# A change to a kernel

A Trainium2 kernel in raw Bass. Each change is traced through the code before it is run; then its result is given, and at the end why.

## The inputs

From the reference program:

~~~python
kernel_name = 'mk_adaln_d1_jaxref_r8_39fba8'
_drawn_inputs = setup_inputs
def setup_inputs(seed: int=0):
    np.random.seed(seed)
    _w = jnp.asarray
    def _L0_attn_setup():
        import jax, jax.numpy as jnp
        import numpy as np
        N_HEADS = 16
        def _alibi_causal_mask(T, n_heads, dtype):
            slopes = (1.0 / jnp.power(2.0, jnp.arange(1, n_heads + 1, dtype=dtype)))[:, None, None]
            idx = jnp.arange(T)
            rel = (idx[None, :] - idx[:, None]).astype(dtype)
            alibi = jnp.tril(rel)
            causal = jnp.where(idx[None, :] > idx[:, None], -jnp.inf, 0.0).astype(dtype)
            return (alibi + causal)[None, :, :] * slopes
        key = jax.random.key(seed)
        ks = jax.random.split(key, 5)
        B, T, C = (2, 256, 128)
        scale = 0.02
        return {'x': jax.random.normal(ks[0], (B, T, C), dtype=jnp.float32), 'W_attn': jax.random.normal(ks[1], (C, 3 * C), dtype=jnp.float32) * scale, 'b_attn': jax.random.normal(ks[2], (3 * C,), dtype=jnp.float32) * scale, 'W_proj': jax.random.normal(ks[3], (C, C), dtype=jnp.float32) * scale, 'b_proj': jax.random.normal(ks[4], (C,), dtype=jnp.float32) * scale}
    _L0_attn_in = _L0_attn_setup()
    def _L0_ffn_setup():
        import jax, jax.numpy as jnp
        import numpy as np
        B, S, D, F_DIM, E, TOPK = (2, 128, 128, 512, 8, 2)
        key = jax.random.key(seed)
        k0, k1, k2, k3 = jax.random.split(key, 4)
        hidden_states = jax.random.normal(k0, (B, S, D), dtype=jnp.float32)
        router_w = jax.random.normal(k1, (E, D), dtype=jnp.float32) * 0.02
        w1 = jax.random.normal(k2, (E, F_DIM, D), dtype=jnp.float32) * 0.02
        w2 = jax.random.normal(k3, (E, D, F_DIM), dtype=jnp.float32) * 0.02
        expert_scale = jnp.ones((E,), dtype=jnp.float32)
        return {'hidden_states': hidden_states, 'router_w': router_w, 'w1': w1, 'w2': w2, 'expert_scale': expert_scale}
    _L0_ffn_in = _L0_ffn_setup()
    _L0_c = _w((lambda *s: np.random.randn(*s).astype(np.float32) * 0.05)(1, 128))
    _L0_wmod = _w((lambda *s: np.random.randn(*s).astype(np.float32) * 0.05)(128, 6 * 128) * 128 ** (-0.5))
    _d = {'L0_attn_x': _L0_attn_in['x'], 'L0_attn_W_attn': _L0_attn_in['W_attn'], 'L0_attn_b_attn': _L0_attn_in['b_attn'], 'L0_attn_W_proj': _L0_attn_in['W_proj'], 'L0_attn_b_proj': _L0_attn_in['b_proj'], 'L0_ffn_router_w': _L0_ffn_in['router_w'], 'L0_ffn_w1': _L0_ffn_in['w1'], 'L0_ffn_w2': _L0_ffn_in['w2'], 'L0_ffn_expert_scale': _L0_ffn_in['expert_scale'], 'L0_c': _L0_c, 'L0_wmod': _L0_wmod}
    _x0 = _d['L0_attn_x']
    _d['L0_attn_x'] = jax.random.normal(jax.random.fold_in(jax.random.key(seed), 1), (1, 2048, 128), dtype=_x0.dtype)
    del _x0
    return _d
def setup_inputs(seed=0):
    import zlib
    import numpy as np
    out = dict(_drawn_inputs(seed))
    spreads = {'L0_ffn_expert_scale': (1.0, 0.6)}
    factors = {'L0_attn_W_attn': 8.0,
     'L0_attn_b_attn': 8.0,
     'L0_attn_W_proj': 8.0,
     'L0_attn_b_proj': 8.0,
     'L0_ffn_router_w': 7.208,
     'L0_ffn_w1': 6.346,
     'L0_ffn_w2': 6.311,
     'L0_c': 5.332,
     'L0_wmod': 5.65}
    for name, (base, spread) in spreads.items():
        noise = np.random.default_rng([zlib.crc32(name.encode()), seed]).standard_normal(out[name].shape)
        drawn = base * np.exp(spread * noise) if base else spread * noise
        out[name] = jnp.asarray(drawn.astype(out[name].dtype))
    for name, factor in factors.items():
        out[name] = (out[name] * factor).astype(out[name].dtype)
    return out
~~~

## The kernel

This version passes the check below. Parts that the changes do not touch are left out, as marked.

~~~python
from contextlib import ExitStack
import numpy as np
import concourse.bass as bass
from concourse import mybir
T, C, H, D = 2048, 128, 16, 8
P = 128
NT = T // P
CW = 512
NC_ = T // CW
TPC = CW // P
HG = 4
G = H // HG
E, F, TOPK = 8, 512, 2
FC = F // P
EPS = 1e-5
BIG = -1e30
PAIR = 3 * D
ALIBI0 = 3 * PAIR
# ... lines 19 to 28 stand in the diff
SECTION = 4
RING1, RING2 = 4, 3
# ... lines 31 to 37 stand in the diff
    return (r + 1) * P if c == j else CW
def vector_work(k):
# ... lines 40 to 46 stand in the diff
    k, rows_ = 0 if first else LEAD, []
    done2 = done1 = 0
    for p in range(NSTEP):
        row = []
        for hh in range(HG):
            x = PASS2_END[p] + hh * PASS2[p] // HG
            for (x0, y0), (x1, y1) in zip(knots, knots[1:]):
                if x0 <= x <= x1:
                    want = y0 + (y1 - y0) * (x - x0) / (x1 - x0)
            while k < NTASK + LEAD and vector_work(k + 1) <= want:
                k += 1
            if p == NSTEP - 1 and hh == HG - 1:
                k = NTASK + LEAD
            row.append(k)
        rows_.append(row)
    return rows_
PLAN = {first: plan(first) for first in (True, False)}
# ... lines 64 to 70 stand in the diff
            continue
        else:
            steps = [q for q in range(NSTEP) if PLAN[first][q][-1] >= end + SETTLE]
            if not steps:
                continue
            at = steps[0]
# ... lines 77 to 87 stand in the diff
    e.sem_inc(s, -n)
class Own:
    def __init__(self, e, s):
        self.e, self.s, self.n = e, s, 0
    def inc(self, ins):
        self.n += 1
        ins.then_inc(self.s, 1)
        return self.n
    def wait(self, n=None):
        self.e.wait_ge(self.s, self.n if n is None else n)
    def reset(self):
        self.wait()
        self.e.sem_inc(self.s, -self.n)
        self.n = 0
def build(nc, a):
    fp32, bf16 = mybir.dt.float32, mybir.dt.bfloat16
    ALU, ACT, AX = mybir.AluOpType, mybir.ActivationFunctionType, mybir.AxisListType
    ds = bass.ds
    with ExitStack() as ctx:
        def sb(name, shape, dt=fp32):
            return ctx.enter_context(nc.sbuf_tensor(name, shape, dt))
        def sem(name):
            return ctx.enter_context(nc.semaphore(name))
        x_sb = sb("x_sb", [P, NT, C])
        ident = sb("ident_sb", [P, P])
        mask = sb("mask_sb", [P, CW])
        wqkv = sb("wqkv", [P, 3 * C])
        bqk = sb("bqk", [P, 2])
        bv_bc = sb("bv_bc", [P, C])
        wproj = sb("wproj_sb", [P, G, C])
        ccol = sb("ccol", [P, 1])
        wmod = sb("wmod", [P, 6 * C])
# ... lines 120 to 126 left out
        gsgn = sb("gsgn", [P, 2, C])
        gabs = sb("gabs", [P, 2, C])
        gate = sb("gate", [P, 2, C])
# ... lines 130 to 133 left out
        xn = sb("xn", [P, NT, C])
        hT = sb("hT", [P, T])
        q32 = sb("q32", [P, 2, CW])
        res = sb("res", [P, 2, CW])
        pieces = sb("pieces", [P, 2, 2, 3, CW], bf16)
        v_all = xn
        v_cur = sb("v_cur", [P, NT, HG, 32])
        q_aug = sb("q_aug", [P, 2 * HG * T], bf16)
        k_aug = sb("k_aug", [P, 2 * HG * T], bf16)
        w1T = q_aug[:, 0:HG * T].bitcast(fp32)
        w2T = k_aug[:, 0:HG * T].bitcast(fp32).rearrange("p (n c) -> p n c", c=C)
        part = sb("part", [P, 2, TPC * HG, NC_])
        junk = sb("junk", [P, RING1, CW], bf16)
        nmax = sb("nmax", [P, 2, TPC, HG])
# ... lines 148 to 153 stand in the diff
        yT = sb("yT", [P, 2, CW])
        yB = sb("yB", [P, 2, CW // 32, 32])
        yN = sb("yN", [P, 2, CW // 32, 32])
        rl = sb("rl", [P, 2, CW // 32])
        yn = sb("yn", [P, G * T])
        lmax = sb("lmax", [P, NT])
        lraw = sb("lraw", [P, NT, E])
        lg = sb("lg", [P, NT, E])
        pr = sb("pr", [P, NT, E])
# ... lines 163 to 170 left out
        hs = probs
        accO = sb("accO", [P, TPC, C])
        b1 = ctx.enter_context(nc.psum_tensor("b1", [P, RING1, CW], fp32))
        b2 = ctx.enter_context(nc.psum_tensor("b2", [P, RING2, CW], fp32))
        pv = ctx.enter_context(nc.psum_tensor("pv", [P, CW], fp32))
        q_dram = nc.dram_tensor("q_scratch", (3, P, 3, T), bf16, kind="Internal").ap()
        k_dram = nc.dram_tensor("k_scratch", (P, 3, T), bf16, kind="Internal").ap()
        x_in = [sem(f"x_in{c}") for c in range(NC_)]
        c_in, wmod_in, w_in, mask_in, late_in = sem("c_in"), sem("wmod_in"), sem("w_in"), sem("mask_in"), sem("late_in")
        modc_s, bqk_s, gate_ps = sem("modc_s"), sem("bqk_s"), sem("gate_ps")
        pad_set, pads_set = sem("pad_set"), sem("pads_set")
        dve_s, act_s, pool_s = sem("dve_self"), sem("act_self"), sem("pool_self")
        dve_g, pool_g = sem("dve_group"), sem("pool_group")
        rB_s, rT_s = sem("rB_s"), sem("rT_s")
        silu_c, silbc_s, mod_ps, mod_s, gate_s = sem("silu_c"), sem("silbc_s"), sem("mod_ps"), sem("mod_s"), sem("gate_s")
        var_s, rstd_s, xn_s, xT_ps, hT_s = sem("var_s"), sem("rstd_s"), sem("xn_s"), sem("xT_ps"), sem("hT_s")
        qk_ps, v_ps, q32_s, qk_used, v_s, piece_s = sem("qk_ps"), sem("v_ps"), sem("q32_s"), sem("qk_used"), sem("v_s"), sem("piece_s")
        piece_out = [sem(f"piece_out{c}") for c in range(NC_)]
        aug0_in = [sem(f"aug0_in{c}") for c in range(NC_)]
# ... lines 190 to 196 stand in the diff
        wp_s, w2_s = sem("wp_s"), sem("w2_s")
        pj_ps, x2_s = sem("pj_ps"), sem("x2_s")
        lraw_s = sem("lraw_s")
        lg_ps, lg_s, pe_s, d_s, ed_s = sem("lg_ps"), sem("lg_s"), sem("pe_s"), sem("d_s"), sem("ed_s")
        up_ready, hs_ready, y_ready, y_free = (sem(n) for n in ("up_ready", "hs_ready", "y_ready", "y_free"))
        out_s, stored = sem("out_s"), sem("stored")
        x_v = a["x"].rearrange("(n p) c -> p n c", p=P)
        o_v = a["out"].rearrange("(n p) c -> p n c", p=P)
        qa4 = q_aug[:, :].rearrange("r (b h t) -> r b h t", b=2, h=HG)
        ka4 = k_aug[:, :].rearrange("r (b h t) -> r b h t", b=2, h=HG)
        block = ctx.enter_context(nc.Block())
        def load_stack(e, g, buf, c0, c1, done):
            t0, t1 = c0 * CW, c1 * CW
            for i in range(3):
                src = q_dram[i].rearrange("(h d) j t -> h (d j) t", d=D)
                e.dma_start(qa4[PAIR * i:PAIR * (i + 1), ds(buf, 1), :, t0:t1].rearrange("r b h t -> r (b h) t"),
                            src[ds(g * HG, HG), :, t0:t1].rearrange("h r t -> r h t")).then_inc(done, 16)
                src = k_dram.rearrange("(h d) j t -> h (d j) t", d=D)
                e.dma_start(ka4[PAIR * i:PAIR * (i + 1), ds(buf, 1), :, t0:t1].rearrange("r b h t -> r (b h) t"),
                            src[ds(g * HG, HG), :, t0:t1].rearrange("h r t -> r h t")).then_inc(done, 16)
        def load_alibi(e, g, buf, done):
            for k, aug in enumerate((qa4, ka4)):
                e.dma_start(aug[ALIBI0:ALIBI0 + 4, ds(buf, 1), :, :].rearrange("r b h t -> r (b h) t"),
                            a["alibi"][k].rearrange("r h t -> r h t")[:, ds(g * HG, HG), :]).then_inc(done, 16)
        @block.sync
        def _(sp):
            for c in range(NC_):
                sp.dma_start(x_sb[:, TPC * c:TPC * (c + 1), :], x_v[:, TPC * c:TPC * (c + 1), :]).then_inc(x_in[c], 16)
            def constant_rows(k):
                sp.wait_ge(pad_set, 2 * k + 2)
                load_alibi(sp, k, k, const_in[k])
                sp.dma_start(ka4[MAX0:MAX0 + 3, k, :, :], a["ones3"]).then_inc(const_in[k], 16)
# ... lines 229 to 238 left out
            def group(g, first, last):
                for p in range(-1, NSTEP):
# ... lines 241 to 247 left out
                    for u in turns(p, first, last):
# ... lines 249 to 252 left out
                        for i in range(3):
                            dst = qa4[MAX0 + i:MAX0 + i + 1, ds(buf, 1), :, t0:t0 + CW]
                            sp.dma_start(dst.rearrange("r b h t -> r (b h) t"),
                                         rows[HG * i:HG * (i + 1), u % 2, :]).then_inc(rows_in[u % 2], 16)
            constant_rows(1)
            for dst, src in ((rwT[:, :], a["rwT"]), (tri8[:, :, :], a["tri8"]), (scale_bc[:, :], a["scale"].to_broadcast([P, E]))):
# ... lines 259 to 271 left out
        def _(pe):
            mm = nc.tensor.matmul
            pe.wait_ge(wmod_in, 16)
            pe.wait_ge(silu_c, 1)
            for n, m in enumerate((0, 1, 3, 4)):
                last = mm(b1[:, 3, n:n + 1], wmod[:, m * C:(m + 1) * C], sil[:, :], start=True, stop=True)
            last.then_inc(mod_ps, 1)
            pe.wait_ge(w_in, 4 * 16)
# ... lines 280 to 283 left out
            for c in range(NC_):
# ... lines 285 to 287 left out
                turn_tokens(c, b2[:, c % 2, :], xT_ps)
                pe.wait_ge(hT_s, c + 1)
                for n in range(2):
                    if c:
                        pe.wait_ge(q32_s, 2 * (c - 1) + n + 1)
                    mm(b1[:, n, :], wqkv[:, n * C:(n + 1) * C], hT[:, c * CW:(c + 1) * CW], start=True, stop=True).then_inc(qk_ps, 1)
                if c:
                    pe.wait_ge(v_s, c)
                for i in range(TPC):
                    t = (TPC * c + i) * P
                    last = mm(b1[:, 2, i * C:(i + 1) * C], hT[:, t:t + P], wqkv[:, 2 * C:3 * C], start=True, stop=True)
                last.then_inc(v_ps, 1)
                if c == 0:
                    pe.wait_ge(silbc_s, 1)
                    pe.wait_ge(modc_s, 1)
                    for n, m in enumerate((2, 5)):
# ... lines 304 to 309 stand in the diff
            pe.sem_inc(yT_pe, 1)
            def banks(c):
                return (b1[:, 0, :], b1[:, 1, :], b1[:, 2, :]) if c < NC_ - 1 else (pv[:, :], b2[:, 2, :], pv[:, :])
            def project(c):
                pe.wait_ge(yn_s, NC_ * (G - 1) + c + 1)
                pe.wait_ge(wp_s, 1)
                if 0 < c < NC_ - 1:
                    pe.wait_ge(x2_s, c)
                for i in range(TPC):
                    t = (TPC * c + i) * P
                    for g in range(G):
                        last = mm(banks(c)[0][:, i * C:(i + 1) * C], yn[:, g * T + t:g * T + t + P], wproj[:, g, :], start=(g == 0), stop=(g == G - 1))
# ... lines 322 to 327 left out
            def logits(c):
                pe.wait_ge(hT_s, NC_ + c + 1)
                pe.wait_ge(late_in, 5 * 16)
                if 0 < c < NC_ - 1:
                    pe.wait_ge(lraw_s, c)
                for i in range(TPC):
                    t = (TPC * c + i) * P
                    last = mm(banks(c)[2][:, i * E:(i + 1) * E], hT[:, t:t + P], rwT[:, :], start=True, stop=True)
                last.then_inc(lg_ps, 1)
            def group(g, first, last):
                cur = 0 if first else 1 if last else pe.snap(g % 2)
                nxt = 1 if first else None if last else pe.snap(1 - cur)
# ... lines 340 to 347 stand in the diff
                    return aug[0:n, ds(buf, 1), hh, t:t + w].rearrange("r b t -> r (b t)")
                def pass1(upto):
                    while at[0] < upto:
# ... lines 351 to 357 stand in the diff
                        if k == NTASK:
                            take(pe, aug_in, (6 if first else 8) * 16)
                            if first:
                                pe.wait_ge(const_in[1], 3 * 16)
                        n_task[0] += 1
                        pe.wait_ge(s1_free, n_task[0])
                        w = (r + 1) * P if c == j else CW
                        mm(b1[:, k % RING1, 0:w], stack(qa4, ROWS1, off, hh, j * CW + r * P, P), stack(ka4, ROWS1, off, hh, c * CW, w),
                           start=True, stop=True).then_inc(s1_ready, 1)
                        at[0] += 1
                def turn(u):
                    take(pe, nmp_s, 1)
                    slot = len(freed) % RING2
                    wait_slot()
                    out = b2[0:3 * HG, slot, 0:CW // 2].bitcast(bf16)
                    for i in range(TPC):
                        last_ = nc.tensor.transpose(out[:, i * P:(i + 1) * P], nmp[:, u % 2, i, :, :], identb[:, :])
                    last_.then_inc(s2_ready, 1)
                    freed.append(None)
                def wait_slot():
                    k = len(freed) - RING2
                    if k >= 0:
                        if freed[k] is None:
                            k += 1
                        pe.wait_ge(*freed[k])
# ... lines 383 to 409 stand in the diff
                        if p == min(PROJECT):
                            assert at[0] == NTASK
                            pe.wait_ge(s1_free, n_task[0] + RING1)
                        for way, do in ((PROJECT, project), (TURN, turn_late), (LOGITS, logits)):
# ... lines 414 to 435 stand in the diff
                        if not (first or last):
                            part_.enter_context(pe.Fori(0, 1))
# ... lines 438 to 445 stand in the diff
            with pe.Fori(1, G - 1) as g:
                group(g, False, False)
                pe.sem_inc(aug_free, 1)
            group(G - 1, False, True)
            pe.wait_ge(late_in, 5 * 16)
            pe.wait_ge(w2_s, 8)
            pe.wait_ge(lraw_s, NC_ - 1)
            pe.sem_inc(hs_ready, RING1)
            pe.sem_inc(y_free, 2)
            def chunk(t0, first):
                def down(e):
                    pe.wait_ge(hs_ready, RING1 + FC * (e + 1))
                    pe.wait_ge(y_free, e + 1)
                    for i in range(TPC):
                        for f in range(FC):
                            last = mm(b2[:, e % 2, i * C:(i + 1) * C], hs[:, e % 2, f, i * P:(i + 1) * P], w2T[:, e * FC + f, :],
                                      start=(f == 0), stop=(f == FC - 1))
                    last.then_inc(y_ready, 1)
                for e in range(E):
                    if first and e in LAST_WAY:
                        {"project": project, "turn": turn_late, "logits": logits}[LAST_WAY[e]](NC_ - 1)
                    for f in range(FC):
                        n = e * FC + f
                        pe.wait_ge(hs_ready, n + 1)
                        mm(b1[:, n % RING1, :], w1T[:, n * P:(n + 1) * P], hT[:, ds(t0, CW)], start=True, stop=True).then_inc(up_ready, 1)
# ... lines 471 to 473 left out
                pe.sem_inc(hs_ready, -E * FC)
                pe.sem_inc(y_free, -E)
# ... lines 476 to 479 left out
        def _(dve):
# ... lines 481 to 493 left out
            def scale_tokens(c):
                norms.append(c)
# ... lines 496 to 506 left out
            dve.wait_ge(w_in, 4 * 16)
# ... lines 508 to 510 left out
            def gates():
                dve.wait_ge(gate_ps, 1)
                g_ps = b1[:, 3, 0:2 * C].rearrange("p (a c) -> p a c", a=2)
                own.inc(nc.vector.tensor_scalar(gsgn[:, :, :], g_ps, 0.0, 2.0, ALU.is_ge, ALU.mult))
# ... lines 515 to 521 left out
            for c in range(NC_):
# ... lines 523 to 530 left out
                nc.vector.tensor_tensor(v_all[:, TPC * c:TPC * (c + 1), :], b1[:, 2, :].rearrange("p (b c) -> p b c", b=TPC),
                                        bv_bc[:, None, :].to_broadcast([P, TPC, C]), ALU.add).then_inc(v_s, 1)
# ... lines 533 to 539 left out
                k = j % 2
                mine.inc(nc.vector.transpose(yB[:, k, :, :].rearrange("p b q -> p (b q)"), yT[:, k, :]))
                mine.wait()
                nc.vector.reciprocal(rl[:, k, :], yB[:, k, :, D]).then_inc(rl_s, 1)
            def norm_b(j):
                take(dve, rB_s, 1)
                k = j % 2
                nc.vector.transpose(yB[:, k, :, :].rearrange("p b q -> p (b q)"), yN[:, k, :, :].rearrange("p b q -> p (b q)")).then_inc(rT_s, 1)
            mine = Own(dve, dve_g)
            def group(first, last):
# ... lines 550 to 556 stand in the diff
                                norm_b(j)
                    upto = PLAN[first][p][-1] if p >= 0 else 0
                    if last:
                        upto = min(upto, NTASK)
                        for way, do in ((PROJECT, residual), (LOGITS, keep_logits), (ROUTE, lambda part_: route(0, part_))):
                            if p in way:
                                do(way[p])
                    while at < upto:
                        k = at % NTASK
                        j, c, r, hh = TASKS[k]
                        n_task += 1
                        dve.wait_ge(s1_ready, n_task)
                        dst = part[:, j % 2, r * HG + hh, c:c + 1]
                        if c == j:
                            w = (r + 1) * P
                            nc.vector.tensor_tensor_reduce(out=junk[:, k % RING1, 0:w], in0=b1[:, k % RING1, 0:w], in1=mask[:, CW - w:CW],
                                                           scale=1.0, scalar=3 * BIG, op0=ALU.add, op1=ALU.max,
                                                           accum_out=dst).then_inc(s1_free, 1)
# ... lines 575 to 581 stand in the diff
                                                    negate=True).then_inc(nmax_s, 1)
                dve.sem_inc(s1_ready, -n_task)
                mine.reset()
            V = nc.vector
            def step(ins):
                own.inc(ins)
                own.wait()
            def residual(c):
                dve.wait_ge(pj_ps, c + 1)
                xc = x_sb[:, TPC * c:TPC * (c + 1), :]
                o = (pv[:, :] if c == NC_ - 1 else b1[:, 0, :]).rearrange("p (b c) -> p b c", b=TPC)
# ... lines 593 to 596 left out
            def keep_logits(c):
                dve.wait_ge(lg_ps, c + 1)
                o = (pv if c == NC_ - 1 else b1[:, 2, :])[:, 0:TPC * E].rearrange("p (n e) -> p n e", e=E)
                V.tensor_copy(lraw[:, TPC * c:TPC * (c + 1), :], o).then_inc(lraw_s, 1)
            def route(k, part):
# ... lines 602 to 604 left out
                if part == 0:
                    dve.wait_ge(lraw_s, 2 * (k + 1))
                    step(V.tensor_reduce(lmax[:, n], lraw[:, n, :], AX.X, ALU.max))
                    V.tensor_tensor(lg[:, n, :], lraw[:, n, :], lmax[:, n].unsqueeze(2).to_broadcast(wide), ALU.subtract).then_inc(lg_s, 1)
                if part == 1:
# ... lines 610 to 612 left out
                    step(V.tensor_tensor(pr[:, n, :], pr[:, n, :], psm[:, n].unsqueeze(2).to_broadcast(wide), ALU.mult))
                    each = [P, NH, E, E]
                    mine_e = pr[:, n, :].unsqueeze(3).to_broadcast(each)
                    other_e = pr[:, n, :].unsqueeze(2).to_broadcast(each)
                    own.inc(V.tensor_tensor(gt[:, n, :, :], other_e, mine_e, ALU.is_gt))
                    step(V.tensor_tensor(eq[:, n, :, :], other_e, mine_e, ALU.is_equal))
                    step(V.tensor_tensor(eq[:, n, :, :], eq[:, n, :, :], tri8[:, None, :, :].to_broadcast(each), ALU.mult))
# ... lines 620 to 622 left out
                        step(V.tensor_scalar(hot[:, b, n, :], rank[:, n, :], float(b), None, ALU.is_equal))
                        step(V.tensor_tensor(lg[:, n, :], hot[:, b, n, :], pr[:, n, :], ALU.mult))
                        step(V.tensor_reduce(ptop[:, b, n], lg[:, n, :], AX.X, ALU.add))
                    V.tensor_tensor(wtop[:, 0, n], ptop[:, 1, n], ptop[:, 0, n], ALU.subtract).then_inc(d_s, 1)
                if part == 2:
                    dve.wait_ge(ed_s, k + 1)
                    step(V.tensor_scalar(psm[:, n], wtop[:, 1, n], 1.0, None, ALU.add))
                    step(V.reciprocal(wtop[:, 0, n], psm[:, n]))
                    step(V.tensor_tensor(wtop[:, 1, n], wtop[:, 1, n], wtop[:, 0, n], ALU.mult))
                    for b in range(TOPK):
# ... lines 633 to 639 stand in the diff
            group(False, True)
            norm_a(3)
            norm_b(3)
            mine.reset()
            cf = comb[:, :, :].rearrange("p n e -> p (n e)")
            xf = x_sb[:, :, :].rearrange("p n c -> p (n c)")
            def chunk(n0, t0, first):
                for e in range(E):
                    if first and e == 1:
                        residual(NC_ - 1)
# ... lines 650 to 652 left out
                    for i in range(TPC):
                        y, w = b2[:, e % 2, i * C:(i + 1) * C], cf[:, ds(n0 + (i * E + e), 1)]
                        if e == 1:
                            last = V.tensor_scalar(accO[:, i, :], y, w, None, ALU.mult)
                        else:
                            acc = accO[:, i, :] if e % 2 else xf[:, ds(t0 + i * C, C)]
                            last = V.scalar_tensor_tensor(acc, y, w, acc, ALU.mult, ALU.add)
# ... lines 660 to 662 left out
                dve.sem_inc(y_ready, -E)
                mine.inc(V.memset(tick[:, 0:1], 0.0))
                mine.wait()
                V.tensor_tensor(xf[:, ds(t0, CW)], xf[:, ds(t0, CW)], accO[:, :, :].rearrange("p b c -> p (b c)"), ALU.add).then_inc(out_s, 1)
                mine.inc(V.memset(tick[:, 2:3], 0.0))
                mine.reset()
            chunk(0, 0, True)
            route(1, 2)
            with dve.Fori(1, NC_) as c:
                chunk(dve.snap(c * (TPC * E)), dve.snap(c * CW), False)
        @block.scalar
# ... lines 674 to 680 stand in the diff
            nc.scalar.activation(sil[:, :], ccol[:, :], ACT.Silu).then_inc(silu_c, 1)
            own = Own(act, act_s)
            def features(c, k):
                act.wait_ge(xT_ps, NC_ * k + c + 1)
                turned_ = b2[:, c % 2, :] if k == 0 else b1[:, 1, :] if c < NC_ - 1 else b2[:, 2, :]
                nc.scalar.activation(hT[:, c * CW:(c + 1) * CW], turned_, ACT.Identity,
                                     bias=modc[:, 2 * k:2 * k + 1], scale=modc[:, 2 * k + 1:2 * k + 2]).then_inc(hT_s, 1)
            act.wait_ge(modc_s, 1)
            act.wait_ge(bqk_s, 1)
# ... lines 690 to 701 left out
            def route_exp(k, b):
                n = slice(2 * TPC * k, 2 * TPC * (k + 1))
                if b == 0:
                    act.wait_ge(lg_s, k + 1)
                    nc.scalar.activation(pr[:, n, :], lg[:, n, :], ACT.Exp).then_inc(pe_s, 1)
                else:
                    act.wait_ge(d_s, k + 1)
                    nc.scalar.activation(wtop[:, 1, n], wtop[:, 0, n], ACT.Exp).then_inc(ed_s, 1)
            def group(first, last):
                n2 = 0
                def turned(u, n2):
                    act.wait_ge(s2_ready, n2)
                    nc.scalar.activation(rows[:, u % 2, :], b2[0:3 * HG, (n2 - 1) % RING2, 0:CW // 2].bitcast(bf16), ACT.Copy).then_inc(rows_s, 1)
                for u in turns(-1, first, last):
                    n2 += 1
# ... lines 717 to 736 stand in the diff
                    if last and p in TURN:
                        features(TURN[p], 1)
                    if last and p in ROUTE_EXP:
                        route_exp(0, ROUTE_EXP[p])
                    if p in START[1:]:
                        j = START.index(p) - 1
                        act.wait_ge(pv_done, p)
                        nc.scalar.activation(yT[:, j % 2, :], pv[:, :], ACT.Copy).then_inc(yT_dve, 1)
                        nc.scalar.activation(tick[:, 8 + j:9 + j], ident[:, 0:1], ACT.Copy).then_inc(yT_pe, 1)
                act.sem_inc(s2_ready, -n2)
                act.sem_inc(pv_done, -NSTEP)
# ... lines 748 to 751 left out
            def chunk(first):
# ... lines 753 to 760 left out
                act.sem_inc(up_ready, -E * FC)
# ... lines 762 to 765 left out
        def _(pool):
            own = Own(pool, pool_s)
            u32 = mybir.dt.uint32
            half = HG * T
            def clear_pads(k):
                pool.wait_ge(rstd_s, norms[0])
                own.wait()
                for aug in (q_aug, k_aug):
                    nc.gpsimd.memset(aug[PAD0:ROWS2, k * half:(k + 1) * half].bitcast(u32), 0).then_inc(pad_set, 1)
# ... lines 775 to 784 left out
            deviation(0)
            clear_pads(0)
            deviation(1)
            own.inc(nc.gpsimd.memset(v_cur[:, :, :, :], 0.0))
            own.wait()
            own.inc(nc.gpsimd.memset(v_cur[:, :, :, D:2 * D], 1.0))
            pool.wait_ge(w_in, 4 * 16)
            own.inc(nc.gpsimd.tensor_copy(identb[:, :], ident[:, :]))
            deviation(2)
# ... lines 794 to 800 stand in the diff
                b = slice(TPC * q, TPC * (q + 1))
                src = v_all[:, b, ds(g * HG * D, HG * D)].rearrange("p b (h d) -> p b h d", d=D)
                nc.gpsimd.tensor_copy(v_cur[:, b, :, 0:D], src).then_inc(v_ready, 1)
            for q in range(3):
                pool.wait_ge(v_s, q + 1)
                values(q, 0)
            pool.wait_ge(v_s, NC_)
            mine = Own(pool, pool_g)
            def cut_maxima(u):
                take(pool, nmax_s, 1)
                k = u % 2
                mine.inc(nc.gpsimd.tensor_copy(nmp[:, k, :, 0, :], nmax[:, k, :, :]))
                mine.wait()
                mine.inc(nc.gpsimd.tensor_tensor(nres[:, k, :, :], nmax[:, k, :, :], nmp[:, k, :, 0, :], ALU.subtract))
                mine.wait()
                mine.inc(nc.gpsimd.tensor_copy(nmp[:, k, :, 1, :], nres[:, k, :, :]))
                mine.wait()
                nc.gpsimd.tensor_tensor(nmp[:, k, :, 2, :], nres[:, k, :, :], nmp[:, k, :, 1, :], ALU.subtract).then_inc(nmp_s, 1)
            def spread(j):
                take(pool, rl_s, 1)
                k = j % 2
                nc.gpsimd.tensor_copy(yN[:, k, :, :], rl[:, k, :].unsqueeze(2).to_broadcast([P, CW // 32, 32])).then_inc(rB_s, 1)
            def normal(j, g):
                take(pool, rT_s, 1)
                k = j % 2
# ... lines 826 to 832 stand in the diff
                        values(3, g)
                    for u in turns(p, first, last):
# ... lines 835 to 853 stand in the diff
                            if not last:
                                values(q, g + 1)
                    if last and START[3] + 2 <= p < START[3] + 10:
                        k = p - START[3] - 2
                        if k == 0:
# ... lines 859 to 865 stand in the diff
                group(g, False, False)
            group(G - 1, False, True)
            spread(3)
            normal(3, G - 1)
            deviation(NC_ - 1)
def kernel(L0_attn_x, L0_attn_W_attn, L0_attn_b_attn, L0_attn_W_proj, L0_attn_b_proj, L0_ffn_router_w, L0_ffn_w1, L0_ffn_w2,
           L0_ffn_expert_scale, L0_c, L0_wmod):
    import ml_dtypes
    import concourse.bacc as bacc
    from concourse.bass_utils import run_bass_kernel_spmd
    f32 = np.float32
    cont = np.ascontiguousarray
    wproj = np.zeros((HG, 32, G, C), f32)
    wproj[:, 0:D] = np.asarray(L0_attn_W_proj).reshape(G, HG, D, C).transpose(1, 2, 0, 3)
    wproj[0, D, 0] = np.asarray(L0_attn_b_proj)
    slope = (2.0 ** -np.arange(1, H + 1)).astype(f32)[:, None]
    t = np.arange(T)
    one = np.ones((H, T), f32)
    alibi = np.stack([np.stack([-P * slope * (t // P), one, -slope * (t % P), one]),
                      np.stack([one, P * slope * (t // P), one, slope * (t % P)])]).astype(ml_dtypes.bfloat16)
    q, k = np.arange(P)[:, None], np.arange(P)[None, :]
    mask = np.zeros((P, CW), f32)
    mask[:, CW - P:] = np.where(k > q, BIG, 0.0)
    ee = np.arange(E)
    arrays = {
        "x": cont(np.asarray(L0_attn_x).reshape(T, C)),
        "wqkv": cont(L0_attn_W_attn),
        "bqk": cont(np.asarray(L0_attn_b_attn)[:2 * C].reshape(2, C).T),
        "bv": cont(np.asarray(L0_attn_b_attn)[2 * C:].reshape(1, C)),
        "wproj": wproj.reshape(P, G, C),
        "rwT": cont(np.asarray(L0_ffn_router_w).T),
        "w1T": cont(np.asarray(L0_ffn_w1).transpose(2, 0, 1).reshape(C, E * F)),
        "w2T": cont(np.asarray(L0_ffn_w2).reshape(E, C, FC, P).transpose(3, 0, 2, 1).reshape(P, E * FC, C)),
        "scale": cont(np.asarray(L0_ffn_expert_scale).reshape(1, E)),
        "ccol": cont(np.asarray(L0_c).reshape(C, 1)),
# ... lines 901 to 906 stand in the diff
    }
    nc = bacc.Bacc("TRN2", target_bir_lowering=False, num_devices=1)
    aps = {n: nc.dram_tensor(f"in_{n}", v.shape, mybir.dt.from_np(v.dtype), kind="ExternalInput").ap() for n, v in arrays.items()}
    aps["out"] = nc.dram_tensor("out_0", (T, C), mybir.dt.float32, kind="ExternalOutput").ap()
    build(nc, aps)
    r = run_bass_kernel_spmd(nc, [{f"in_{n}": v for n, v in arrays.items()}], core_ids=[0])
    return np.asarray(r.results[0]["out_0"]).reshape(1, T, C)
~~~

## The check

Each version is built for the chip and then run in the instruction-level simulator with its race detector on. The run must end, and the outputs must be finite and agree with the reference within bounds. A version can fail by a data race, a semaphore race, a deadlock, NaN or inf, wrong values, a read of memory that it has not written, or a refusal by the build. The simulator fills memory that was never written with NaN and refuses most reads of bytes that still belong to an earlier tile.

## Change 1, to the kernel above

~~~diff
--- before.py
+++ after.py
@@ -19,10 +19,11 @@
 MAX0 = 93
 ROWS1, ROWS2 = MAX0, MAX0 + 3
 PAD0 = 64
-STEPS = [(j, sb) for j in range(NC_) for sb in range(TPC * (j + 1))]
-START = [0, 4, 12, 24, 40]
+STEPS = [(j, kbs) for j in range(NC_) for kbs in [[kb] for kb in range(TPC * j)] + [[TPC * j], [TPC * j + 1, TPC * j + 3], [TPC * j + 2]]]
 NSTEP = len(STEPS)
+START = [[s[0] for s in STEPS].index(j) for j in range(NC_)] + [NSTEP]
 TASKS = [(j, c, r, hh) for j in range(NC_) for c in range(j + 1) for r in range(TPC) for hh in range(HG)]
+TSTART = [TPC * HG * j * (j + 1) // 2 for j in range(NC_ + 1)]
 NTASK = len(TASKS)
 LEAD = 88
 SETTLE = 8
@@ -31,7 +32,7 @@
 def width(j, sb):
     return CW - P * max(0, sb - TPC * j)
 OVER, VECTOR = 60, 2.45
-PASS2 = [HG * width(j, kb) for j, kb in STEPS]
+PASS2 = [HG * sum(width(j, kb) for kb in kbs) for j, kbs in STEPS]
 PASS2_END = [sum(PASS2[:p]) for p in range(NSTEP + 1)]
 def task_width(k):
     j, c, r, _ = TASKS[k % NTASK]
@@ -40,7 +41,7 @@
     return sum(task_width(i) + OVER for i in range(k))
 def plan(first):
     if first:
-        knots = [(PASS2_END[START[j]], vector_work(TPC * START[j + 1] + SETTLE + (12 if j else 4))) for j in range(NC_)]
+        knots = [(PASS2_END[START[j]], vector_work(TSTART[j + 1] + SETTLE + (12 if j else 4))) for j in range(NC_)]
         knots.append((PASS2_END[NSTEP], vector_work(NTASK + LEAD)))
     else:
         knots = [(0, vector_work(LEAD)), (PASS2_END[NSTEP], vector_work(NTASK + LEAD))]
@@ -64,7 +65,7 @@
 def turns(p, first, last):
     found = []
     for u in range(2 * NC_ if not last else NC_):
-        end = TPC * START[u % NC_ + 1] + NTASK * (u // NC_)
+        end = TSTART[u % NC_ + 1] + NTASK * (u // NC_)
         if first and u == 0:
             at = -1
         elif end + SETTLE <= (0 if first else LEAD):
@@ -77,11 +78,12 @@
         if at == p:
             found.append(u)
     return found
-PROJECT = {21: 0, 22: 1, 30: 2}
-TURN = {24: 0, 25: 1, 33: 2}
-LOGITS = {26: 0, 27: 1, 35: 2}
-ROUTE = {28: 0, 31: 1, 36: 2}
-ROUTE_EXP = {29: 0, 35: 1}
+NORM_AT = ((2, 3), (START[1] + 2, 0), (START[2] + 1, 1), (START[3] + 1, 2))
+PROJECT = {19: 0, 20: 1, 27: 2}
+TURN = {22: 0, 23: 1, 30: 2}
+LOGITS = {24: 0, 25: 1, 32: 2}
+ROUTE = {26: 0, 29: 1, 33: 2}
+ROUTE_EXP = {27: 0, 32: 1}
 LAST_WAY = {2: "project", 3: "turn", 4: "logits"}
 def take(e, s, n):
     e.wait_ge(s, n)
@@ -148,6 +150,7 @@
         nres = sb("nres", [P, 2, TPC, HG])
         nmp = sb("nmp", [P, 2, TPC, 3, HG], bf16)
         identb = sb("identb", [P, P], bf16)
+        maskT = sb("maskT_sb", [P, P], bf16)
         rows = sb("rows", [3 * HG, 2, CW], bf16)
         tick = sb("tick", [P, 32])
         probs = sb("probs", [P, 2, HG, CW])
@@ -190,7 +193,7 @@
         aug_in, aug_free, const_in = sem("aug_in"), sem("aug_free"), [sem("const_in0"), sem("const_in1")]
         s1_ready, s1_free = sem("s1_ready"), sem("s1_free")
         tick_s, nmax_s, nmp_s = sem("tick_s"), sem("nmax_s"), sem("nmp_s")
-        s2_ready, exp_done, exp_diag, diag_done = sem("s2_ready"), sem("exp_done"), sem("exp_diag"), sem("diag_done")
+        s2_ready, exp_done = sem("s2_ready"), sem("exp_done")
         rows_s, rows_in = sem("rows_s"), [sem("rows_in0"), sem("rows_in1")]
         pv_done, yT_pe, yT_dve, rl_s, yN_s, yn_s = sem("pv_done"), sem("yT_pe"), sem("yT_dve"), sem("rl_s"), sem("yN_s"), sem("yn_s")
         v_used, v_ready = sem("v_used"), sem("v_ready")
@@ -304,6 +307,7 @@
                         last = mm(b1[:, 3, n * C:(n + 1) * C], silbc[:, :], wmod[:, m * C:(m + 1) * C], start=True, stop=True)
                     last.then_inc(gate_ps, 1)
             pe.wait_ge(gate_s, 1)
+            pe.wait_ge(mask_in, 3 * 16)
             pe.wait_ge(q32_s, 2 * NC_)
             pe.wait_ge(v_s, NC_)
             pe.sem_inc(s1_free, RING1)
@@ -340,8 +344,7 @@
                 n_task = [0]
                 at = [0 if first else LEAD]
                 freed = []
-                count = {"exp": 0, "diag": 0}
-                exps, diags = [], []
+                n_exp = [0]
                 def stack(aug, n, buf, hh, t, w):
                     if isinstance(buf, int):
                         return aug[0:n, buf, hh, t:t + w]
@@ -351,7 +354,7 @@
                         k = at[0]
                         j, c, r, hh = TASKS[k % NTASK]
                         off = cur if k < NTASK else nxt
-                        if first and k < NTASK and k == TPC * START[j]:
+                        if first and k < NTASK and k == TSTART[j]:
                             pe.wait_ge(aug0_in[j], 6 * 16)
                         if first and k == 0:
                             pe.wait_ge(const_in[0], 3 * 16)
@@ -383,27 +386,26 @@
                 def step(p):
                     if p == 0:
                         for u in turns(-1, first, last):
-                            pass1(TPC * START[u + 1] + SETTLE)
+                            pass1(TSTART[u + 1] + SETTLE)
                             turn(u)
                     if p < NSTEP:
-                        j, kb = STEPS[p]
-                        w = width(j, kb)
-                        diag = kb >= TPC * j
+                        j, kbs = STEPS[p]
                         if p == START[j]:
                             take(pe, rows_in[j % 2], 3 * 16)
                         for hh in range(HG):
                             pass1(min(PLAN[first][p][hh], NTASK) if last else PLAN[first][p][hh])
                             wait_slot()
-                            ins = mm(b2[:, len(freed) % RING2, 0:w], stack(ka4, ROWS2, cur, hh, kb * P, P), stack(qa4, ROWS2, cur, hh, (j + 1) * CW - w, w),
-                                     start=True, stop=True)
+                            bank, at_ = b2[:, len(freed) % RING2, :], 0
+                            for kb in kbs:
+                                w, diag = width(j, kb), kb >= TPC * j
+                                ins = mm(bank[:, at_:at_ + w], stack(ka4, ROWS2, cur, hh, kb * P, P), stack(qa4, ROWS2, cur, hh, (j + 1) * CW - w, w),
+                                         start=True, stop=True)
+                                if diag:
+                                    ins = mm(bank[:, at_:at_ + P], identb[:, :], maskT[:, :], start=False, stop=True, skip_group_check=True)
+                                at_ += w
                             ins.then_inc(s2_ready, 1)
-                            if diag:
-                                count["diag"] += 1
-                            if w > P:
-                                count["exp"] += 1
-                            freed.append((exp_done, count["exp"]) if w > P else (diag_done, count["diag"]))
-                        exps.append(count["exp"])
-                        diags.append(count["diag"])
+                            n_exp[0] += 1
+                            freed.append((exp_done, n_exp[0]))
                         for u in turns(p, first, last):
                             turn(u)
                     if last:
@@ -414,22 +416,21 @@
                             if p in way:
                                 do(way[p])
                     if p >= 1:
-                        j, kb = STEPS[p - 1]
-                        w = width(j, kb)
-                        diag = kb >= TPC * j
-                        if w > P:
-                            pe.wait_ge(exp_done, exps[p - 1])
-                        if diag:
-                            pe.wait_ge(diag_done, diags[p - 1])
-                        if kb == 0:
+                        j, kbs = STEPS[p - 1]
+                        pe.wait_ge(exp_done, HG * p)
+                        if kbs[0] == 0:
                             take(pe, yT_pe, 1)
-                        if kb % TPC == 0 and kb // TPC == j:
+                        if kbs[0] == TPC * j:
                             take(pe, v_ready, 1)
-                        for hh in range(HG):
-                            ins = mm(pv[32 * hh:32 * hh + 32, CW - w:CW], v_cur[:, kb, hh, :], probs[:, (p - 1) % 2, hh, 0:w],
-                                     start=(kb == 0), stop=(kb == TPC * (j + 1) - 1), skip_group_check=True)
-                            if hh == 0 and (p - 1 == 0 or (p - 1 - START[3] in (4, 8, 12))):
-                                ins.then_inc(v_used, 1)
+                        at_ = 0
+                        for kb in kbs:
+                            w = width(j, kb)
+                            for hh in range(HG):
+                                ins = mm(pv[32 * hh:32 * hh + 32, CW - w:CW], v_cur[:, kb, hh, :], probs[:, (p - 1) % 2, hh, at_:at_ + w],
+                                         start=(kb == 0), stop=(p == START[j + 1]), skip_group_check=True)
+                                if hh == 0 and (p - 1 == 0 or (p - 1 - START[3] in (4, 8, 12))):
+                                    ins.then_inc(v_used, 1)
+                            at_ += w
                         ins.then_inc(pv_done, 1)
                 for p0 in range(0, NSTEP + 1, SECTION):
                     with ExitStack() as part_:
@@ -438,8 +439,7 @@
                         for p in range(p0, min(p0 + SECTION, NSTEP + 1)):
                             step(p)
                 pe.sem_inc(s1_free, -n_task[0])
-                pe.sem_inc(exp_done, -count["exp"])
-                pe.sem_inc(diag_done, -count["diag"])
+                pe.sem_inc(exp_done, -n_exp[0])
             pe.sem_inc(aug_free, 1)
             group(0, True, False)
             pe.sem_inc(aug_free, 1)
@@ -550,7 +550,7 @@
                 n_task, at = 0, 0 if first else LEAD
                 for p in range(-1, NSTEP):
                     if p >= 0:
-                        for base, j in ((5, 3), (5, 0), (START[2] + 1, 1), (START[3] + 1, 2)):
+                        for base, j in NORM_AT:
                             if p == base and not (first and j == 3):
                                 norm_a(j)
                             if p == base + 2 and not (first and j == 3):
@@ -575,7 +575,7 @@
                         else:
                             nc.vector.tensor_reduce(dst, b1[:, k % RING1, :], AX.X, ALU.max).then_inc(s1_free, 1)
                         at += 1
-                        if k + 1 == TPC * START[j + 1]:
+                        if k + 1 == TSTART[j + 1]:
                             mine.inc(nc.vector.memset(tick[:, 0:1], 0.0))
                             mine.wait()
                             nc.vector.tensor_reduce(nmax[:, j % 2, :, :].rearrange("p r h -> p (r h)"), part[:, j % 2, :, 0:j + 1], AX.X, ALU.max,
@@ -633,7 +633,7 @@
                         step(V.tensor_tensor(hot[:, b, n, :], hot[:, b, n, :], wtop[:, b, n].unsqueeze(2).to_broadcast(wide), ALU.mult))
                     step(V.tensor_tensor(comb[:, n, :], hot[:, 0, n, :], hot[:, 1, n, :], ALU.add))
                     step(V.tensor_tensor(comb[:, n, :], comb[:, n, :], scale_bc[:, None, :].to_broadcast(wide), ALU.mult))
-            dve.wait_ge(mask_in, 2 * 16)
+            dve.wait_ge(mask_in, 3 * 16)
             group(True, False)
             with dve.Fori(1, G - 1):
                 group(False, False)
@@ -674,7 +674,7 @@
         def _(act):
             for dst, src, done in ((ccol[:, :], a["ccol"], c_in), (wmod[:, :], a["wmod"], wmod_in), (ident[:, :], a["ident"], w_in),
                                    (wqkv[:, :], a["wqkv"], w_in), (bqk[:, :], a["bqk"], w_in),
-                                   (bv_bc[:, :], a["bv"].to_broadcast([P, C]), w_in), (mask[:, :], a["mask"], mask_in),
+                                   (bv_bc[:, :], a["bv"].to_broadcast([P, C]), w_in), (mask[:, :], a["mask"], mask_in), (maskT[:, :], a["maskT"], mask_in),
                                    (wproj[:, :, :], a["wproj"], mask_in)):
                 act.dma_start(dst, src).then_inc(done, 16)
             act.wait_ge(c_in, 16)
@@ -717,20 +717,13 @@
                     turned(u, n2)
                 for p in range(NSTEP + 1):
                     if p < NSTEP:
-                        j, kb = STEPS[p]
-                        w = width(j, kb)
-                        diag = kb >= TPC * j
+                        w = PASS2[p] // HG
                         if p >= 2:
                             act.wait_ge(pv_done, p - 1)
                         for hh in range(HG):
                             n2 += 1
                             act.wait_ge(s2_ready, n2)
-                            bank = b2[:, (n2 - 1) % RING2, :]
-                            cut = P if diag else 0
-                            if diag:
-                                nc.scalar.activation(probs[:, p % 2, hh, 0:P], bank[:, 0:P], ACT.Exp).then_inc(exp_diag, 1)
-                            if w > cut:
-                                nc.scalar.activation(probs[:, p % 2, hh, cut:w], bank[:, cut:w], ACT.Exp).then_inc(exp_done, 1)
+                            nc.scalar.activation(probs[:, p % 2, hh, 0:w], b2[:, (n2 - 1) % RING2, 0:w], ACT.Exp).then_inc(exp_done, 1)
                         for u in turns(p, first, last):
                             n2 += 1
                             turned(u, n2)
@@ -794,7 +787,7 @@
             clear_pads(1)
             deviation(3)
             pool.wait_ge(gate_s, 1)
-            pool.wait_ge(mask_in, 2 * 16)
+            pool.wait_ge(mask_in, 3 * 16)
             nc.gpsimd.tensor_tensor(wproj[:, :, :], wproj[:, :, :], gate[:, 0:1, :].to_broadcast([P, G, C]), ALU.mult).then_inc(wp_s, 1)
             own.wait()
             def values(q, g):
@@ -826,7 +819,6 @@
                 nc.gpsimd.tensor_tensor(yn[:, ds(g * T + j * CW, CW)], yT[:, k, :], yB[:, k, :, :].rearrange("p b q -> p (b q)"),
                                         ALU.mult).then_inc(yn_s, 1)
             def group(g, first, last):
-                n_diag = 0
                 for p in range(-1, NSTEP + 1):
                     if p == 1:
                         take(pool, v_used, 1)
@@ -835,19 +827,12 @@
                         cut_maxima(u)
                     if last and p in PROJECT:
                         deviation(PROJECT[p])
-                    for base, j in ((5, 3), (5, 0), (START[2] + 1, 1), (START[3] + 1, 2)):
+                    for base, j in NORM_AT:
                         if not (first and j == 3):
                             if p == base + 1:
                                 spread(j)
                             if p == base + 3:
                                 normal(j, g - 1 if j == 3 else g)
-                    if 0 <= p < NSTEP and STEPS[p][1] >= TPC * STEPS[p][0]:
-                        for hh in range(HG):
-                            n_diag += 1
-                            pool.wait_ge(exp_diag, n_diag)
-                            t = probs[:, p % 2, hh, 0:P]
-                            nc.gpsimd.affine_select(out=t, in_=t, compare_op=ALU.is_ge, fill=0.0, base=0, pattern=[[1, P]],
-                                                    channel_multiplier=-1).then_inc(diag_done, 1)
                     for q in range(3):
                         if p == START[3] + TPC * (q + 1) + 1:
                             take(pool, v_used, 1)
@@ -859,7 +844,6 @@
                             pool.wait_ge(late_in, 5 * 16)
                         w = w2T[:, 4 * k:4 * k + 4, :]
                         nc.gpsimd.tensor_tensor(w, w, gate[:, 1:2, :].to_broadcast([P, 4, C]), ALU.mult).then_inc(w2_s, 1)
-                pool.sem_inc(exp_diag, -n_diag)
                 mine.reset()
             group(0, True, False)
             with pool.Fori(1, G - 1) as g:
@@ -901,6 +885,7 @@
         "wmod": cont(L0_wmod),
         "ident": np.eye(P, dtype=f32),
         "mask": mask,
+        "maskT": cont(mask[:, CW - P:].T).astype(ml_dtypes.bfloat16),
         "alibi": alibi,
         "ones3": np.ones((3, HG, T), ml_dtypes.bfloat16),
         "tri8": cont(np.broadcast_to((ee[None, :] < ee[:, None]).astype(f32), (P, E, E))),
~~~

### Trace

1. Hunks in order.
- `STEPS` holds lists of key blocks, with 4j+1 and 4j+3 paired; `START` and `NSTEP` follow it, and `TSTART` is new.
- `PASS2` sums widths. `plan`, `turns` and the task boundaries use `TSTART`.
- `NORM_AT`, `PROJECT`, `TURN`, `LOGITS`, `ROUTE` and `ROUTE_EXP` get new step numbers.
- `maskT` (SBUF bf16 [128,128]) is added. `exp_diag` and `diag_done` go.
- PE waits `mask_in` at 48. Score steps add an `identb` by `maskT` matmul into `b2`, with one `exp_done` per head.
- PV loops over `kbs`; `stop` changes.
- DVE and Pool wait `mask_in` at 48. ACT loads `maskT` and does one Exp per head. Pool loses `affine_select`.
- The host adds the `maskT` array.

2. Step table. Each j has 4j+3 steps: 3, 7, 11, 15. So `START` = [0, 3, 10, 21, 36] and `NSTEP` = 36. `TSTART` = [0, 16, 48, 96, 160], equal to the old `TPC * START`. Widths of a pair are 384 + 128 = 512 fp32, exactly one bank. Sections run from 0 to 36, and the last holds p = 36 alone.

3. Does the mask accumulate correctly? The score matmul with `start=True` sets bits over its columns; the mask matmul with `start=False` adds at `at_:at_+P`. In the pair, the second `start=True` clears the whole bank's bits, as the Trainium skill's PSUM page says, but not the data. Columns 0:384 already have their mask by then, and 384:512 gets its own. `maskT[k,q]` is BIG where k > q, and the first 128 queries of each diagonal block start at kb*128. The arithmetic closes.

4. Who writes `identb` and `maskT` first? Pool copies `identb`, then reaches `own.wait()` before any `nmp_s` increment. PE takes `nmp_s` in `turn(0)` before the first score matmul. `maskT` is on `mask_in`, three DMAs of 16, and PE waits for 48. Closed.

5. Exp and PV. Exp covers 0:512 for the pair; PV reads 0:384 for 4j+1 and 384:512 for 4j+3, landing in `pv` columns `CW - w:CW`. ACT waits `pv_done` p-1 before reusing `probs[:, p % 2]`. `pe.wait_ge(exp_done, HG * p)` covers all four heads of step p-1. The increments of `v_used` at offsets 4, 8, 12 of j=3 fall on single-block steps, so there is one each. Closed.

6. Where do the turns fall now? The choice is the first q with `PLAN[first][q][-1] >= end + SETTLE`. In the first group, u=1 has end = `TSTART[2]` = 48, so the plan must reach 56.
The first knots are (0, vector_work(16+8+4 = 28)) and (`PASS2_END[3]`, vector_work(48+8+12 = 68)), with `PASS2_END[3]` = 4*(512+512+256) = 5120.
Sixteen diagonal tasks cost 4*(128+256+384+512) + 16*60 = 6080; a full-width task costs 572, sixteen of them 9152.
vector_work(28) = 6080 + 12*572 = 12944.
vector_work(48) = 6080 + 9152 + 6080 = 21312.
vector_work(56) = 21312 + 8*572 = 25888.
vector_work(68) = 21312 + 20*572 = 32752.

7. Step p=0, hh=3: x = 1536, want = 12944 + 19808*0.3 = 18886, below 25888. Step p=1, hh=3: x = 2048 + 3*2048//4 = 3584, want = 12944 + 19808*0.7 = 26810, above 25888; k reaches 57. So `turns(1, True, False)` = [1].
With the old steps, p=1 had width 384: x = 2048 + 1152 = 3200, want = 12944 + 19808*0.625 = 25324, below 25888. There u=1 fell at p=2. The wider paired step moves the turn one step earlier.

8. Does the order at p=1 still hold? Pool's group at p=1 runs `take(pool, v_used, 1)`, then `values(3, g)`, and only then `for u in turns(p, first, last)` with `cut_maxima(u)`. So `cut_maxima(1)`, the source of the second `nmp_s`, sits behind `v_used`.
PE's `step(1)` issues its scores, then `for u in turns(p, first, last): turn(u)`, whose first line is `take(pe, nmp_s, 1)`. The PV part, `if p >= 1:`, comes after it. `ins.then_inc(v_used, 1)` for p-1 = 0 is inside that PV part.

9. Could `v_used` or `nmp_s` hold a spare count? The first `nmp_s` comes from `cut_maxima(0)` at p=-1 and was taken by `turn(0)` in step 0. `v_used` is incremented only in the PV loop; the first increment is at p=1. The PE lines just before the group raise `s1_free`, `yT_pe` and `aug_free`, not `v_used`. No spare exists.
So PE waits for `nmp_s`, which Pool gives after `v_used`, which PE gives after that wait. Both queues are issued in order and neither can skip. DVE can finish `nmax` for u=1, but that does not release Pool.

10. Other turns, briefly. The first group's u=2 and u=3 need 104 and 168, while the knots at `START[2]` and `START[3]` aim at 116 and 180; the last step before each lies only 256 columns short, so both come in time. In later groups u=2 falls at p=4, u=3 at p=18, u=4 at p=22 and u=5 at about p=28, each clear of p=1 and of its own `START`. There the `rows_in` takes find their rows. The unprinted SP lines are not needed for the cycle.

11. Weighing. The mask accumulation and paired PV hold by steps 3 to 5. The cycle of steps 7 to 9 is met on every schedule, in the first group at p=1, before any output. The forecast is a deadlock between PE (on `nmp_s`) and Pool (on `v_used`).

Verdict before the run: it deadlocks (chance of passing: 3 in 100).

### Result

The version deadlocked.

~~~text
DeadlockException: Deadlock detected!
simulate(): machine quiescent with 18 timeline(s) still parked — deadlock:
  core 0 I-137: parked on SemWait { wait: SyncWait { sync_type: semaphore, id: 156, ant_name: Some("rows_s"), wait_mode: sem_ge_imm, wait_value: Some(1), wait_reg: None }, receive_overhead_ns: 0 }
  core 0 I-591: parked on SemWait { wait: SyncWait { sync_type: semaphore, id: 153, ant_name: Some("nmp_s"), wait_mode: sem_ge_imm, wait_value: Some(1), wait_reg: None }, receive_overhead_ns: 12 }
  core 0 I-6572: parked on SemWait { wait: SyncWait { sync_type: semaphore, id: 149, ant_name: Some("s1_ready"), wait_mode: sem_ge_imm, wait_value: Some(58), wait_reg: None }, receive_overhead_ns: 7 }
[cut]
~~~

## Trying a fix

Steps 7 to 9 found it: the message, which is cut, has PE parked on `nmp_s` >= 1, SP on `rows_s` >= 1 behind it, and DVE on `s1_ready` >= 58, past the planned 57. Pool must cut u=1 before taking `v_used`; moving that take keeps PE's order.

~~~diff
--- before.py
+++ after.py
@@ -821,9 +821,9 @@
             def group(g, first, last):
                 for p in range(-1, NSTEP + 1):
+                    for u in turns(p, first, last):
+                        cut_maxima(u)
                     if p == 1:
                         take(pool, v_used, 1)
                         values(3, g)
-                    for u in turns(p, first, last):
-                        cut_maxima(u)
                     if last and p in PROJECT:
                         deviation(PROJECT[p])
~~~

At p=1 `cut_maxima(1)` now needs only `nmax_s`, so PE passes `turn(1)`, reaches PV and raises `v_used`. The later `v_used` takes already follow the turns, and `v_ready` keeps its order. The main risk is a hidden race, since Pool's diagonal semaphore chain is gone; `spread` and `norm_b` still order the `yT` and `yB` reuse. Values of the paired PSUM bank have not been seen either. A pass is likely. Chance of passing: 83 in 100.

The patched version passed the check.

The patched version passes, so the cycle is cured in the simulator (it was not run on a chip). Only the first group's p=1 changes: `values(3, g)` now follows `cut_maxima(1)`. "Pool must cut u=1 before taking `v_used`" is too strong: PE could issue its PV before `turn(u)`. "`spread` and `norm_b` still order" all reuse is false for `yT` slot 0 between groups: `normal(2)` precedes `values(0, g + 1)`, whose `v_ready` PE takes before ACT's write at p=3.

## Why change 1 failed

The deciding rule comes from the code: each engine issues its own stream in order, and a wait cannot be met by an increment that lies behind it.

The earlier kernel had the same order on Pool and PE, but its step 1 was 384 wide. The plan fell short of 56 there and u=1 came at p=2, after `v_used` was raised. The cycle is in the program's semaphores, so a chip would hang too (not run).

The trace in hindsight. Steps 7 to 9 decided it. Recounted: 12944, 25888, 26810 and the old 25324 all hold, as do the later turns at p=4, 18, 22 and 28. The pass of the patched version bears out steps 3 to 5 on the mask accumulation, the paired PV and `identb`, as far as the simulator goes. Step 10 set aside the unprinted SP lines, and the cycle did not rest on them. The trace named no second fault, and the run showed none.

To carry over. When a change alters step widths or counts that feed a computed schedule, recompute the step at which each scheduled action lands. At that step, compare the order of waits and increments on both engines that exchange semaphores.
